# A change to a kernel

A Trainium2 kernel in raw Bass. Each change is traced through the code before it is run; then its result is given, and at the end why.

## The inputs

From the reference program:

~~~python
kernel_name = 'mk_recurrent_d1_jaxref_r4_b219f5'
_drawn_inputs = setup_inputs
def setup_inputs(seed: int=0):
    np.random.seed(seed)
    _w = jnp.asarray
    def _L0_attn_setup():
        import jax, jax.numpy as jnp
        import numpy as np
        BASE_THETA = 0.5
        K_DOP = 0.2
        K_NOR = 0.15
        K_SERO = 0.1
        DIM = 256
        key = jax.random.key(seed)
        ks = jax.random.split(key, 9)
        scale = 1.0 / np.sqrt(DIM)
        x = jax.random.normal(ks[0], (2, 512, DIM), dtype=jnp.float32)
        Wq = jax.random.normal(ks[1], (DIM, DIM), dtype=jnp.float32) * scale
        bq = jnp.zeros((DIM,), dtype=jnp.float32)
        Wk = jax.random.normal(ks[2], (DIM, DIM), dtype=jnp.float32) * scale
        bk = jnp.zeros((DIM,), dtype=jnp.float32)
        Wv = jax.random.normal(ks[3], (DIM, DIM), dtype=jnp.float32) * scale
        bv = jnp.zeros((DIM,), dtype=jnp.float32)
        Wo = jax.random.normal(ks[4], (DIM, DIM), dtype=jnp.float32) * scale
        bo = jnp.zeros((DIM,), dtype=jnp.float32)
        return {'x': x, 'Wq': Wq, 'bq': bq, 'Wk': Wk, 'bk': bk, 'Wv': Wv, 'bv': bv, 'Wo': Wo, 'bo': bo}
    _L0_attn_in = _L0_attn_setup()
    def _L0_ffn_setup():
        import jax, jax.numpy as jnp
        import numpy as np
        TOP_K = 2
        key = jax.random.key(seed)
        k1, k2, k3 = jax.random.split(key, 3)
        B, S, H, E = (4, 512, 256, 8)
        x = jax.random.normal(k1, (B, S, H), dtype=jnp.float32)
        gate_w = jax.random.normal(k2, (E, H), dtype=jnp.float32) / np.sqrt(H)
        gate_b = jnp.zeros((E,), dtype=jnp.float32)
        expert_w = jax.random.normal(k3, (E, H, H), dtype=jnp.float32) / np.sqrt(H)
        expert_b = jnp.zeros((E, H), dtype=jnp.float32)
        return {'x': x, 'gate_w': gate_w, 'gate_b': gate_b, 'expert_w': expert_w, 'expert_b': expert_b}
    _L0_ffn_in = _L0_ffn_setup()
    _d = {'L0_attn_x': _L0_attn_in['x'], 'L0_attn_Wq': _L0_attn_in['Wq'], 'L0_attn_bq': _L0_attn_in['bq'], 'L0_attn_Wk': _L0_attn_in['Wk'], 'L0_attn_bk': _L0_attn_in['bk'], 'L0_attn_Wv': _L0_attn_in['Wv'], 'L0_attn_bv': _L0_attn_in['bv'], 'L0_attn_Wo': _L0_attn_in['Wo'], 'L0_attn_bo': _L0_attn_in['bo'], 'L0_ffn_gate_w': _L0_ffn_in['gate_w'], 'L0_ffn_gate_b': _L0_ffn_in['gate_b'], 'L0_ffn_expert_w': _L0_ffn_in['expert_w'], 'L0_ffn_expert_b': _L0_ffn_in['expert_b']}
    _x0 = _d['L0_attn_x']
    _d['L0_attn_x'] = jax.random.normal(jax.random.fold_in(jax.random.key(seed), 1), (1, 4096, 256), dtype=_x0.dtype)
    del _x0
    return _d
def setup_inputs(seed=0):
    import zlib
    import numpy as np
    out = dict(_drawn_inputs(seed))
    spreads = {'L0_attn_bq': (0.0, 0.8),
     'L0_attn_bk': (0.0, 0.8),
     'L0_attn_bv': (0.0, 0.342),
     'L0_attn_bo': (0.0, 0.342),
     'L0_ffn_gate_b': (0.0, 0.8),
     'L0_ffn_expert_b': (0.0, 0.8)}
    factors = {}
    for name, (base, spread) in spreads.items():
        noise = np.random.default_rng([zlib.crc32(name.encode()), seed]).standard_normal(out[name].shape)
        drawn = base * np.exp(spread * noise) if base else spread * noise
        out[name] = jnp.asarray(drawn.astype(out[name].dtype))
    for name, factor in factors.items():
        out[name] = (out[name] * factor).astype(out[name].dtype)
    return out
~~~

## The kernel

This version passes the check below. Parts that the changes do not touch are left out, as marked.

~~~python
from contextlib import ExitStack
import concourse.bass as bass
from concourse import mybir
F32 = mybir.dt.float32
F32R = mybir.dt.float32r
I32 = mybir.dt.int32
U32 = mybir.dt.uint32
ALU = mybir.AluOpType
ACT = mybir.ActivationFunctionType
AX = mybir.AxisListType
P = 128
S = 4096
D = 256
KD = D // P
E = 8
NT = S // P
GT = 2
NG = NT // GT
GW = GT * P
BANK = 512
VG = D + E
EPS = 1e-5
RSQRT_MAGIC = float(0x5F3759DF)
BATCHES = (2, 3, 5, 6)
BEND = [sum(BATCHES[:n + 1]) for n in range(len(BATCHES))]
BT = max(BATCHES) * GT
UT = 2
UR = UT * P
NU = 2 * S // UR + E - 1
XBUF = 3
REGION = S + UR
SPARE = E - 1
XROWS = E * REGION + SPARE * UR
XPARTS = (4, 12, 16)
XEND = [sum(XPARTS[:n + 1]) for n in range(len(XPARTS))]
NB = S // GW
KPC = 4
CPB = NT // KPC
NS = NB * CPB
RING = 12
EXP_LAG = 10
SHIFT_LAG = 9
PV_LAG = 12
PBUF = 2
VW = D + 2
EARLY = 7
UNITS = (0, 0, 0, 0, 0, 20, 19)
def after(engine, semaphore, count):
    if count > 0:
        engine.wait_ge(semaphore, count)
class Steps:
    def __init__(self, engine, semaphore):
        self.engine, self.semaphore, self.n = engine, semaphore, 0
    def count(self, instruction):
        self.n += 1
        instruction.then_inc(self.semaphore, 1)
    def wait(self):
        self.engine.wait_ge(self.semaphore, self.n)
    def wait_for(self, instruction):
        self.count(instruction)
        self.wait()
def passes(hi, lo, moving_hi, moving_lo):
    return ((hi, moving_hi), (hi, moving_lo), (lo, moving_hi))
def build(nc, x, wq, wk, wv, wo_t, small, gate_0, expert_rows, expert_0, bo, out):
    xs_dram = nc.dram_tensor("expert_rows_scratch", [XROWS, D], F32).ap()
    ys_dram = nc.dram_tensor("expert_out_scratch", [NU * UR, D], F32).ap()
    xt_dram = nc.dram_tensor("xn_t_scratch", [NG, 2, P, KD, GW], F32).ap()
    x2, out2 = x[0], out[0]
    ctx = ExitStack()
    with ctx:
        def sb(name, shape, dt=F32, where=ctx, side="left"):
            return where.enter_context(nc.sbuf_tensor(name, shape, dt, side=side))
        def ps(name, shape, where):
            return where.enter_context(nc.psum_tensor(name, shape, F32))
        def sem(name):
            return ctx.enter_context(nc.semaphore(name))
        ident = sb("ident", [P, P])
        k_hi = sb("k_hi", [P, KD, S], F32R)
        k_lo = sb("k_lo", [P, KD, S], F32R)
        with ExitStack() as shared:
            wq_f = sb("wq_f", [P, KD, D], F32, shared)
            wk_f = sb("wk_f", [P, KD, D], F32, shared)
        xq = [(sb("xq_hi0", [P, KD, GW], F32R), sb("xq_lo0", [P, KD, GW], F32R))]
        slot = sb("slot", [P, NT, 2], U32)
        y_row = sb("y_row", [P, NT, 2], U32)
        weight = sb("weight", [P, NT, 2])
        k_ready, k_hi_done, k_lo_done, v_lo = map(sem, ("k_ready", "k_hi_done", "k_lo_done", "v_lo"))
        st_stored = [sem(f"st_stored{f}") for f in range(NG)]
        scattered = [sem(f"scattered{b}") for b in range(len(BATCHES))]
        ones_set, counted, weighted, slots_done = map(sem, ("ones_set", "counted", "weighted", "slots_done"))
        ffn = ExitStack()
        ew_hi = sb("ew_hi", [P, KD, E * D], F32R, ffn, "right")
        with ExitStack() as shared:
            ew = sb("ew", [P, KD, E * D], F32, shared, "right")
        ew_lo = sb("ew_lo", [P, KD, E * D], F32R, ffn, "right")
        idx = sb("idx", [P, NU], F32, ffn, "right")
        count = sb("count", [P, E], F32, ffn, "right")
        ends = sb("ends", [1, E], I32, ffn, "right")
        skip = sb("skip", [P, E], F32, ffn, "right")
        zeros = sb("zeros", [P, P], F32, ffn, "right")
        table = sb("table", [1, 2, NU], I32, ffn, "right")
        ew_low, padded = sem("ew_low"), sem("padded")
        phase12 = ExitStack()
        x_all = sb("x_all", [P, NT, D], F32, phase12, "right")
        a_hi = sb("a_hi", [P, KD, D], F32R, phase12, "right")
        a_lo = sb("a_lo", [P, KD, D], F32R, phase12, "right")
        vg_hi = sb("vg_hi", [P, KD, VG], F32R, phase12, "right")
        vg_lo = sb("vg_lo", [P, KD, VG], F32R, phase12, "right")
        ew0 = sb("ew0", [P, E * D], F32, phase12, "right")
        tri = sb("tri", [P, P], F32, phase12, "right")
        ones = sb("ones", [P, P], F32, phase12, "right")
        not0 = sb("not0", [P, 1], F32, phase12, "right")
        stats = sb("stats", [P, NT, 6], F32, phase12, "right")
        total = sb("total", [P, NT], F32, phase12, "right")
        spread = sb("spread", [P, NT], F32, phase12, "right")
        var = sb("var", [P, NT], F32, phase12, "right")
        newton = sb("newton", [P, NT], F32, phase12, "right")
        rstd = sb("rstd", [P, NT], F32, phase12, "right")
        shift = sb("shift", [P, NT], F32, phase12, "right")
        rev = sb("rev", [P, 1, E], F32, phase12, "right")
        logits = sb("logits", [P, NT, E], F32, phase12, "right")
        top1 = sb("top1", [P, BT, 1], F32, phase12, "right")
        top2 = sb("top2", [P, BT, 1], F32, phase12, "right")
        rank1 = sb("rank1", [P, BT, 1], F32, phase12, "right")
        rank2 = sb("rank2", [P, BT, 1], F32, phase12, "right")
        equal = sb("equal", [P, BT, E], F32, phase12, "right")
        rest = sb("rest", [P, BT, E], F32, phase12, "right")
# ... lines 128 to 132 left out
        before = sb("before", [P, 1, E], F32, phase12, "right")
        gexp = sb("gexp", [P, BT, E + 1], F32, phase12, "right")
        gsum = sb("gsum", [P, BT, 1], F32, phase12, "right")
        ginv = sb("ginv", [P, BT, 1], F32, phase12, "right")
        ps_x = ps("ps_x", [P, 2, KD, GW], phase12)
        ps_r = ps("ps_r", [P, BANK], phase12)
        ps_a = ps("ps_a", [P, KD, D], phase12)
        EW_PARTS = [(k, slice(h, h + E * D // 2)) for k in (1, 0) for h in (0, E * D // 2)]
# ... lines 141 to 149 left out
        def group(a, f):
            return a[:, :, f * GW:(f + 1) * GW]
        def xn_transposes(pe, f):
            pe.wait_ge(xn_ready, f + 1)
            after(pe, xt_lo, f - 1)
            for t in range(GT):
                for k in range(KD):
                    tr = nc.tensor.transpose(ps_x[:, f % 2, k, t * P:(t + 1) * P],
                                             x_all[:, f * GT + t, k * P:(k + 1) * P], ident[:])
            tr.then_inc(xt_ready, 1)
        def normalise(act, f):
            part = next(n for n, end in enumerate(XEND) if f * GT < end)
            act.wait_ge(ln_done[part], 1)
            for t in range(GT):
                tile = f * GT + t
                last = nc.scalar.activation(x_all[:, tile, 1:], x_all[:, tile, 1:], ACT.Identity,
                                            scale=rstd[:, tile:tile + 1], bias=shift[:, tile:tile + 1])
            last.then_inc(xn_ready, 1)
        def xn_high(act, f):
            act.wait_ge(xt_ready, f + 1)
            nc.scalar.copy(group(k_hi, f), ps_x[:, f % 2]).then_inc(xt_hi, 1)
        def xn_low(dve, f):
            dve.wait_ge(xt_hi, f + 1)
            nc.vector.tensor_tensor(group(k_lo, f), ps_x[:, f % 2], group(k_hi, f).bitcast(F32), ALU.subtract
                                    ).then_inc(xt_lo, 1)
        def statistics(dve, tiles):
            for tile in tiles:
                part = next(n for n, end in enumerate(XEND) if tile < end)
                dve.wait_ge(x_part[part], 16)
                nc.vector.bn_stats(stats[:, tile, :], x_all[:, tile, :]).then_inc(stats_done, 1)
        def layer_norm_terms(engine, unit, step, part, beside=None):
            tiles = slice(XEND[part] - XPARTS[part], XEND[part])
# ... lines 182 to 202 left out
        with nc.Block() as block:
            with ExitStack() as ph:
# ... lines 205 to 219 left out
                def load_x(engine, n):
                    tiles = slice(XEND[n] - XPARTS[n], XEND[n])
                    engine.dma_start(x_all[:, tiles, :], x2[tiles.start * P:tiles.stop * P, :].rearrange("(t p) d -> p t d", p=P)
                                     ).then_inc(x_part[n], 16)
                def rows(a):
                    return a.rearrange("(k p) n -> p k n", p=P)
                def less_first(unit, full, raw, col):
                    for k in range(KD):
                        unit.tensor_scalar(full[:, k, 1:], raw[:, k, 1:], raw[:, k, 0:1], None, ALU.subtract)
                    return unit.tensor_copy(full[:, :, 0:1], small_sb[:, :, E + col:E + col + 1])
                @block.sync
                def _(sp):
                    load_x(sp, 0)
                    sp.dma_start(wv_sb[:], rows(wv)).then_inc(v_in, 16)
                    sp.dma_start(wo_sb[:], rows(wo_t)).then_inc(o_in, 16)
                    load_x(sp, 1)
                    load_x(sp, 2)
                    sp.dma_start(wq_sb[:], rows(wq)).then_inc(qk_in, 16)
                    sp.dma_start(wk_sb[:], rows(wk)).then_inc(qk_in, 16)
                    sp.dma_start(ew0[:], expert_0.partition_broadcast(P)).then_inc(ew0_in, 16)
                    for k in (1, 0):
                        sp.dma_start(ew[:, k, :], expert_rows[k * P:(k + 1) * P, :]).then_inc(ew_in[k], 16)
                @block.gpsimd
                def _(pool):
                    nc.gpsimd.memset(ident[:], 0.0).then_inc(pool_const, 1)
                    nc.gpsimd.iota(idx_i[:], [[1, NU]], base=0, channel_multiplier=0).then_inc(pool_const, 1)
                    nc.gpsimd.memset(ones[:], 1.0).then_inc(pool_const, 1)
                    nc.gpsimd.memset(tri[:], 1.0).then_inc(pool_const, 1)
                    pool.wait_ge(pool_const, 4)
                    nc.gpsimd.affine_select(out=ident[:], in_=ident[:], compare_op=ALU.not_equal, fill=1.0, base=0,
                                            pattern=[[-1, P]], channel_multiplier=1).then_inc(pool_const, 1)
                    nc.gpsimd.affine_select(out=tri[:], in_=tri[:], compare_op=ALU.is_gt, fill=0.0, base=0,
                                            pattern=[[1, P]], channel_multiplier=-1).then_inc(pool_const, 1)
                    layer_norm_terms(pool, nc.gpsimd, Steps(pool, ln_steps[1]), 1)
# ... lines 254 to 268 left out
                def _(act):
                    act.dma_start(small_sb[:], small).then_inc(small_in, 16)
                    act.dma_start(gw0[:], gate_0.partition_broadcast(P)).then_inc(gate_in, 16)
                    act.dma_start(bo_sb[:], bo).then_inc(o_in, 16)
                    normalise(act, 0)
                    xn_high(act, 0)
                    normalise(act, 1)
                    act.wait_ge(v_product, 1)
                    nc.scalar.copy(vg_hi[:, :, 0:D], ps_b[:]).then_inc(v_high, 1)
                @block.vector
                def _(dve):
# ... lines 280 to 292 left out
                    def fold_values():
                        dve.wait_ge(v_in, 16)
                        dve.wait_ge(small_in, 16)
                        less_first(nc.vector, wv_f, wv_sb, 2).then_inc(v_folded, 1)
# ... lines 297 to 316 left out
            A_STEP = 11
            ENDS_STEP = NG + 3
            def load_queries(sp, j):
                after(sp, scores, CPB * (j - 1))
                for n, part in enumerate(xq[j % 2]):
                    sp.dma_start(part[:].bitcast(F32), xt_dram[j, n]).then_inc(xq_loaded[j % 2], 16)
            def ps_k(g):
                return ps_v[:, g // 2 % 2, g % 2].rearrange("p (k n) -> p k n", k=KD)
            @block.sync
            def _(sp):
                def pad(first_row):
                    sp.dma_start(xs_dram[first_row, :].rearrange("(p t) d -> p (t d)", t=UT).rearrange("p (c n) -> p c n", n=P),
                                 zeros[:].rearrange("p (o n) -> p o n", o=1).broadcast_to([P, UT * D // P, P])
                                 ).then_inc(padded, 16)
# ... lines 331 to 344 left out
            def _(pool):
                layer_norm_terms(pool, nc.gpsimd, Steps(pool, ln_steps[2]), 2)
                for b, end in enumerate(BEND):
# ... lines 348 to 358 left out
                    for tile in range((end - BATCHES[b]) * GT, end * GT):
                        for n in range(2):
                            pool.indirect_dma_start(xs_dram[:, :], bass.IndirectOffsetOnAxis(slot[:, tile, n:n + 1], 0),
                                                    x_all[:, tile, :], None).then_inc(scattered[b], 16)
            @block.tensor
            def _(pe):
# ... lines 365 to 387 left out
                def ranks(b):
                    n = BATCHES[b] * GT
                    pe.wait_ge(both_done, b + 1)
                    after(pe, cum_done, b)
                    out = ps_r[:, 0:BT * E].rearrange("p (t e) -> p t e", e=E)
                    nc.tensor.matmul(out[:, 0:n], ones[:], before[:].broadcast_to([P, n, E]), start=True, stop=False)
                    for back in range(1, n):
                        nc.tensor.matmul(out[:, 0:n], ones[:], both[:, BT - back:BT - back + n], start=False, stop=False)
                    nc.tensor.matmul(out[:, 0:n], tri[:], both[:, BT:BT + n], start=False, stop=True).then_inc(rank_ready, 1)
# ... lines 397 to 425 left out
            def _(act):
                def split_v(f):
                    act.wait_ge(vg_ready, f + 1)
                    nc.scalar.copy(vals[:, f * GT:(f + 1) * GT, 0:D], ps_v[:, f % 2, :, 0:D])
                    nc.scalar.copy(logits[:, f * GT:(f + 1) * GT, :], ps_v[:, f % 2, :, D:VG]).then_inc(v_hi, 1)
                def split_k(g):
                    act.wait_ge(k_ready, g + 1)
                    act.wait_ge(st_stored[g], 32)
                    nc.scalar.copy(group(k_hi, g), ps_k(g)).then_inc(k_hi_done, 1)
                def expert_high(n):
                    k, half = EW_PARTS[n]
                    act.wait_ge(ew_diff, n + 1)
                    nc.scalar.copy(ew_hi[:, k, half], ew[:, k, half]).then_inc(ew_high, 1)
                def gate_exp(b):
                    n = BATCHES[b] * GT
                    act.wait_ge(diff_ready, b + 1)
                    nc.scalar.activation(gexp[:, 0:n], gexp[:, 0:n], ACT.Exp).then_inc(gexp_ready, 1)
# ... lines 443 to 450 left out
                for f in range(2, 2 * NG):
# ... lines 452 to 457 left out
                    if f == A_STEP + 1:
                        act.wait_ge(a_product, 1)
                        nc.scalar.copy(a_hi[:], ps_a[:]).then_inc(a_high, 1)
                    if f < NG:
                        split_v(f)
# ... lines 463 to 469 left out
            def _(dve):
                gate = Steps(dve, gate_steps)
                def split_v(f):
                    dve.wait_ge(v_hi, f + 1)
                    nc.vector.tensor_tensor(vals[:, f * GT:(f + 1) * GT, VW:VW + D], ps_v[:, f % 2, :, 0:D],
                                            vals[:, f * GT:(f + 1) * GT, 0:D].bitcast(F32), ALU.subtract
                                            ).then_inc(v_lo, 1)
                def split_k(g):
                    dve.wait_ge(k_hi_done, g + 1)
                    nc.vector.tensor_tensor(group(k_lo, g), ps_k(g), group(k_hi, g).bitcast(F32), ALU.subtract
                                            ).then_inc(k_lo_done, 1)
                def expert_diff(n):
                    k, half = EW_PARTS[n]
                    dve.wait_ge(ew0_in, 16)
                    dve.wait_ge(ew_in[k], 16)
                    nc.vector.scalar_tensor_tensor(ew[:, k, half], ew0[:, half], not0[:] if k == 0 else -1.0, ew[:, k, half],
                                                   ALU.mult, ALU.add).then_inc(ew_diff, 1)
                def expert_low(n):
                    k, half = EW_PARTS[n]
                    dve.wait_ge(ew_high, n + 1)
                    nc.vector.tensor_tensor(ew_lo[:, k, half], ew[:, k, half], ew_hi[:, k, half].bitcast(F32),
                                            ALU.subtract).then_inc(ew_low, 1)
                def batch(b):
                    n = BATCHES[b] * GT
                    return n, slice(BEND[b] * GT - n, BEND[b] * GT)
                def pick_first(b):
                    n, tiles = batch(b)
                    dve.wait_ge(v_hi, BEND[b])
                    after(dve, diff_ready, b)
                    gate.wait_for(nc.vector.tensor_reduce(top1[:, 0:n], logits[:, tiles], AX.X, ALU.max))
# ... lines 500 to 532 left out
                def logit_diffs(b):
                    n, tiles = batch(b)
                    after(dve, weighted, b)
                    nc.vector.tensor_tensor(gexp[:, 0:n, E:], top2[:, 0:n], top1[:, 0:n], ALU.subtract)
                    nc.vector.tensor_tensor(gexp[:, 0:n, 0:E], logits[:, tiles], top1[:, 0:n].broadcast_to([P, n, E]),
                                            ALU.subtract).then_inc(diff_ready, 1)
                def gate_weights(b):
                    n, tiles = batch(b)
                    dve.wait_ge(gexp_ready, b + 1)
                    gate.wait_for(nc.vector.tensor_reduce(gsum[:, 0:n], gexp[:, 0:n, 0:E], AX.X, ALU.add))
                    gate.wait_for(nc.vector.reciprocal(ginv[:, 0:n], gsum[:, 0:n]))
                    nc.vector.tensor_scalar(weight[:, tiles, 0:1], ginv[:, 0:n], 0.5, None, ALU.mult)
                    nc.vector.scalar_tensor_tensor(weight[:, tiles, 1:2], gexp[:, 0:n, E:], 0.5, ginv[:, 0:n],
                                                   ALU.mult, ALU.mult).then_inc(weighted, 1)
# ... lines 547 to 557 left out
                for f in range(2, 2 * NG):
                    if f + 2 < NG:
                        xn_low(dve, f + 2)
                    if f in BEND[1:]:
                        pick_first(BEND.index(f))
                        pick_second(BEND.index(f))
                    if f - 1 in BEND[1:]:
                        slots(BEND.index(f - 1))
                    if f < NG:
                        split_v(f)
                    else:
                        split_k(f - NG)
                    if f - 1 in BEND[1:]:
                        logit_diffs(BEND.index(f - 1))
                    if f == A_STEP + 1:
                        dve.wait_ge(a_high, 1)
                        nc.vector.tensor_tensor(a_lo[:], ps_a[:], a_hi[:].bitcast(F32), ALU.subtract).then_inc(a_low, 1)
                    if f - 3 in BEND:
                        gate_weights(BEND.index(f - 3))
                    if f - NG - 1 in range(len(EW_PARTS)):
                        expert_diff(f - NG - 1)
                    if f - NG - 4 in range(len(EW_PARTS)):
                        expert_low(f - NG - 4)
                    if f == ENDS_STEP + 1:
                        dve.wait_ge(rank_ready, len(BATCHES) + 1)
                        nc.vector.tensor_copy(ends[:], ps_r[0:1, 0:E])
                        nc.vector.scalar_tensor_tensor(count[:], idx[:, 0:E], -float(REGION), ps_r[:, 0:E], ALU.mult, ALU.add
                                                       ).then_inc(counted, 1)
            phase12.close()
            att = ExitStack()
            th = sb("th", [P, KPC, GW], F32, att)
            zmax = sb("zmax", [P, KPC, GW], F32, att)
            ring = [sb(f"ring{n}", [P, KPC, GW], F32, att) for n in range(EARLY)]
            ps_s = ps("ps_s", [P, 2, KPC, GW], att)
            xr = sb("xr", [P, XBUF, UT, D], F32, ffn, "right")
            xt2_hi = sb("xt2_hi", [P, 2, KD, UR], F32R, ffn, "right")
            xt2_lo = sb("xt2_lo", [P, 2, KD, UR], F32R, ffn, "right")
            y_sb = sb("y_sb", [P, 2, UT, D], F32, ffn, "right")
            ffn_ps = ExitStack()
            ps_t = ps("ps_t", [P, 2, KD, UR], ffn_ps)
            ps_y = ps("ps_y", [P, 2, UT, D], ffn_ps)
            th_done, a_done, c_done, tz_done, b_done = map(sem, ("th_done", "a_done", "c_done", "tz_done", "b_done"))
            table_steps, table_ready = sem("table_steps"), sem("table_ready")
            xr_loaded = [sem(f"xr_loaded{n}") for n in range(XBUF)]
            y_stored = [sem("y_stored0"), sem("y_stored1")]
            t_ready, t_hi, t_lo, y_ready, y_out = map(sem, ("t_ready", "t_hi", "t_lo", "y_ready", "y_out"))
            TABLE_STEP = 2
            UEND = [sum(UNITS[:n + 1]) for n in range(EARLY)]
            def units(s):
                return range(UEND[s] - UNITS[s], UEND[s])
            third = ps_y[:].rearrange("p a t d -> p (a t) d")
            UNITS_FROM = next(s for s in range(EARLY) if UNITS[s])
            assert UNITS_FROM == 5
            def chunk_ps(s):
                return third if s in (1, 4) else ps_s[:, {2: 1, 3: 0}.get(s, s % 2)]
            def score(s):
                j, c = s // CPB, s % CPB
                for kt in range(KPC):
                    key = slice((c * KPC + kt) * P, (c * KPC + kt + 1) * P)
                    n = 0
                    for k in range(KD):
                        for left, right in passes(k_hi[:, k, key], k_lo[:, k, key],
                                                  xq[j % 2][0][:, k, :], xq[j % 2][1][:, k, :]):
                            mm = nc.tensor.matmul(chunk_ps(s)[:, kt, :], left, right, start=n == 0, stop=n == 3 * KD - 1)
                            n += 1
                mm.then_inc(scores, 1)
            def tanh_half(act, s):
                act.wait_ge(scores, s + 1)
                after(act, a_done, s)
                nc.scalar.activation(th[:], chunk_ps(s), ACT.Tanh, scale=0.5).then_inc(th_done, 1)
            def tanh_full(act, s):
                act.wait_ge(a_done, s + 1)
                nc.scalar.activation(chunk_ps(s), chunk_ps(s), ACT.Tanh).then_inc(tz_done, 1)
            def running_max(dve, s):
                dve.wait_ge(th_done, s + 1)
                if s % CPB == 0:
                    nc.vector.tensor_scalar(zmax[:], chunk_ps(s), 0.0, None, ALU.max).then_inc(c_done, 1)
                else:
                    dve.wait_ge(c_done, s)
                    nc.vector.scalar_tensor_tensor(zmax[:], chunk_ps(s), 0.0, zmax[:], ALU.max, ALU.max).then_inc(c_done, 1)
            def add_relu(s):
                nc.vector.scalar_tensor_tensor(ring[s % RING][:], chunk_ps(s), 0.0, th[:], ALU.max, ALU.add).then_inc(a_done, 1)
            def theta(dve, s):
                dve.wait_ge(tz_done, s + 1)
                er = ring[s % RING]
                nc.vector.scalar_tensor_tensor(er[:], chunk_ps(s), 1.5, er[:], ALU.mult, ALU.add).then_inc(b_done, 1)
            @block.sync
            def _(sp):
                def load_unit(u):
                    after(sp, t_ready, u - XBUF + 1)
                    row = sp.value_load(table[0:1, 0, u:u + 1], min_val=0, max_val=XROWS - UR)
                    sp.dma_start(xr[:, u % XBUF].rearrange("p t d -> p (t d)"),
                                 xs_dram[bass.ds(row, UR), :].rearrange("(p t) d -> p (t d)", t=UT)
                                 ).then_inc(xr_loaded[u % XBUF], 16)
                for f in range(NG):
                    sp.wait_ge(st_stored[f], 32)
# ... lines 654 to 661 left out
            def _(pe):
                def transposes(u):
                    pe.wait_ge(xr_loaded[u % XBUF], 16 * (u // XBUF + 1))
                    after(pe, t_lo, u - 1)
                    for t in range(UT):
                        for k in range(KD):
                            tr = nc.tensor.transpose(ps_t[:, u % 2, k, t * P:(t + 1) * P],
                                                     xr[:, u % XBUF, t, k * P:(k + 1) * P], ident[:])
                    tr.then_inc(t_ready, 1)
                def experts(u, col):
                    pe.wait_ge(t_lo, u + 1)
                    after(pe, y_out, u - 1)
                    for t in range(UT):
                        n = 0
                        for k in range(KD):
                            hi, lo = (a[:, u % 2, k, t * P:(t + 1) * P] for a in (xt2_hi, xt2_lo))
                            for left, right in passes(hi, lo, *(w[:, k, bass.ds(col, D)] for w in (ew_hi, ew_lo))):
                                mm = nc.tensor.matmul(ps_y[:, u % 2, t, :], left, right, start=n == 0, stop=n == 3 * KD - 1)
                                n += 1
                    mm.then_inc(y_ready, 1)
# ... lines 682 to 684 left out
                pe.wait_ge(counted, 1)
                for s in range(EARLY):
                    after(pe, b_done, {2: 0, 3: 1, 4: 2, 5: 3, 6: 4}.get(s, 0))
                    score(s)
                    for u in units(s):
                        if u == 0:
                            pe.wait_ge(table_ready, 1)
                            transposes(0)
                            pe.wait_ge(b_done, UNITS_FROM)
                        col = pe.value_load(table[0:1, 1, u:u + 1], min_val=0, max_val=(E - 1) * D)
                        if u + 1 < NU:
                            transposes(u + 1)
                        experts(u, col)
            @block.scalar
            def _(act):
                def split(u):
                    act.wait_ge(t_ready, u + 1)
                    after(act, y_ready, u - 1)
                    nc.scalar.copy(xt2_hi[:, u % 2], ps_t[:, u % 2]).then_inc(t_hi, 1)
                def evict(u):
                    act.wait_ge(y_ready, u + 1)
                    after(act, y_stored[u % 2], 16 * (u // 2))
                    nc.scalar.copy(y_sb[:, u % 2], ps_y[:, u % 2]).then_inc(y_out, 1)
                def store_unit(u):
                    act.wait_ge(y_out, u + 1)
                    act.dma_start(ys_dram[u * UR:(u + 1) * UR, :].rearrange("(p t) d -> p t d", t=UT), y_sb[:, u % 2]
                                  ).then_inc(y_stored[u % 2], 16)
                act.wait_ge(weighted, len(BATCHES))
                for s in range(EARLY):
                    if s < UNITS_FROM:
                        tanh_half(act, s)
                    if 1 <= s <= UNITS_FROM:
                        tanh_full(act, s - 1)
                    for n, u in enumerate(units(s)):
                        if u == 0:
                            split(0)
                        if u + 1 < NU:
                            split(u + 1)
                        if n == 0:
                            tanh_half(act, s)
                        if n == 2:
                            tanh_full(act, s)
                        if u > 0:
                            evict(u - 1)
                            store_unit(u - 1)
                evict(NU - 1)
                store_unit(NU - 1)
            @block.vector
            def _(dve):
                step = Steps(dve, table_steps)
                def low(u):
                    dve.wait_ge(t_hi, u + 1)
                    nc.vector.tensor_tensor(xt2_lo[:, u % 2], ps_t[:, u % 2], xt2_hi[:, u % 2].bitcast(F32), ALU.subtract
                                            ).then_inc(t_lo, 1)
                room, room2 = (ring[n][:].rearrange("p k q -> p (k q)") for n in (TABLE_STEP + 1, EARLY - 1))
                tiles, last, bound = room[:, 896:904], room[:, 904:912], room[:, 920:936]
                most = S // UR
                def across(a, n, m):
                    return a.rearrange("p (n o) -> p n o", o=1).broadcast_to([P, n, m])
                def down(a, n, m):
                    return a.rearrange("p (o m) -> p o m", o=1).broadcast_to([P, n, m])
                def unit_table():
                    passed = room[:, 0:NU * E].rearrange("p (i e) -> p i e", e=E)
                    full = room[:, 512:640].rearrange("p (e m) -> p e m", e=E)
                    upto = room[:, 640:704].rearrange("p (e f) -> p e f", e=E)
                    expert, row = room[:, 704:704 + NU], room[:, 768:768 + NU]
                    dve.wait_ge(counted, 1)
                    nc.vector.tensor_tensor(upto, across(idx[:, 0:E], E, E), down(idx[:, 0:E], E, E), ALU.is_ge)
                    step.wait_for(nc.vector.tensor_scalar(bound, idx[:, 0:most], float(UR), None, ALU.mult))
                    step.wait_for(nc.vector.tensor_tensor(full, across(count[:], E, most), down(bound, E, most), ALU.is_gt))
                    step.wait_for(nc.vector.tensor_reduce(tiles, full, AX.X, ALU.add))
                    nc.vector.tensor_scalar(skip[:], tiles, -float(UR), float(REGION), ALU.mult, ALU.add)
                    step.wait_for(nc.vector.tensor_tensor(upto, upto, down(tiles, E, E), ALU.mult))
                    step.wait_for(nc.vector.tensor_reduce(last, upto, AX.X, ALU.add))
                    step.wait_for(nc.vector.tensor_tensor(passed, across(idx[:], NU, E), down(last, NU, E), ALU.is_ge))
                    step.wait_for(nc.vector.tensor_reduce(expert, passed, AX.X, ALU.add))
                    nc.vector.tensor_scalar(expert, expert, float(E - 1), float(D), ALU.min, ALU.mult)
                    step.wait_for(nc.vector.tensor_tensor(passed, passed, down(skip[:], NU, E), ALU.mult))
                    step.wait_for(nc.vector.tensor_reduce(row, passed, AX.X, ALU.add))
                    step.wait_for(nc.vector.scalar_tensor_tensor(row, idx[:], float(UR), row, ALU.mult, ALU.add))
                    nc.vector.tensor_copy(table[:, 0, :], row[0:1])
                    nc.vector.tensor_copy(table[:, 1, :], expert[0:1]).then_inc(table_ready, 1)
                    dve.wait_ge(table_ready, 1)
                def result_rows():
                    pairs = NT * 2
                    passed = room2[:, 0:pairs * E].rearrange("p (i e) -> p i e", e=E)
                    row, skipped, region = room2[:, 512:576], room2[:, 576:640], room2[:, 640:648]
                    nc.vector.tensor_copy(row, slot[:].rearrange("p t n -> p (t n)"))
                    step.wait_for(nc.vector.tensor_scalar(region, idx[:, 0:E], float(REGION), float(REGION), ALU.mult, ALU.add))
                    step.wait_for(nc.vector.tensor_tensor(passed, across(row, pairs, E), down(region, pairs, E), ALU.is_ge))
                    step.wait_for(nc.vector.tensor_tensor(passed, passed, down(skip[:], pairs, E), ALU.mult))
                    step.wait_for(nc.vector.tensor_reduce(skipped, passed, AX.X, ALU.add))
                    step.wait_for(nc.vector.tensor_tensor(y_row[:].rearrange("p t n -> p (t n)"), row, skipped, ALU.subtract))
                def rows_gone(b):
                    dve.wait_ge(scattered[b], 16 * 2 * GT * BATCHES[b])
                for s in range(EARLY):
                    if 3 <= s:
                        rows_gone(min(s - 3, 2))
                    if s < UNITS_FROM:
                        running_max(dve, s)
                        add_relu(s)
                    if 1 <= s <= UNITS_FROM:
                        theta(dve, s - 1)
                    if s == TABLE_STEP:
                        rows_gone(0)
                        unit_table()
                    for n, u in enumerate(units(s)):
                        if u == 6:
                            rows_gone(2)
                            result_rows()
                        if u == 0:
                            low(0)
                        if u + 1 < NU:
                            low(u + 1)
                        if n == 0:
                            running_max(dve, s)
                        if n == 1:
                            add_relu(s)
                        if n == 3:
                            theta(dve, s)
            ffn_ps.close()
            ffn.close()
            with ExitStack() as ph:
                yg = sb("yg", [P, GT, 2, D], F32, ph)
                x_in3 = sb("x_in3", [P, 2, D], F32, ph)
                xq.append((sb("xq_hi1", [P, KD, GW], F32R, ph), sb("xq_lo1", [P, KD, GW], F32R, ph)))
                top_z = sb("top_z", [P, 2, 1, GW], F32, ph)
                p_hi = sb("p_hi", [P, PBUF, KPC, GW], F32R, ph)
                p_lo = sb("p_lo", [P, PBUF, KPC, GW], F32R, ph)
                zfold = sb("zfold", [P, GW], F32, ph)
                row_max = sb("row_max", [P, 2, 1], F32, ph)
                rinv = sb("rinv", [P, 2, 1], F32, ph)
                ring += [sb(f"ring{n}", [P, KPC, GW], F32, ph) for n in range(EARLY, RING)]
                ps_m = ps("ps_m", [P, 2, GW], ph)
                ps_w = ps("ps_w", [P, 2, D], ph)
                ps_o = ps("ps_o", [P, 2, BANK], ph)
                x_loaded, out_stored = [sem("x_loaded0"), sem("x_loaded1")], [sem("out_stored0"), sem("out_stored1")]
                yg_loaded = [sem("yg_loaded0"), sem("yg_loaded1")]
                folded, zt_ready, max_done, top_ready, top_done = map(sem, ("folded", "zt_ready", "max_done", "top_ready", "top_done"))
                d_done, exp_done, p_hi_done, p_lo_done, pv_done = map(sem, ("d_done", "exp_done", "p_hi_done", "p_lo_done", "pv_done"))
                d_last, p_lo_last = sem("d_last"), sem("p_lo_last")
                y1_done, mix_done, tanh_done, g_done = map(sem, ("y1_done", "mix_done", "tanh_done", "g_done"))
                rinv_done, gated, att_done = map(sem, ("rinv_done", "gated", "att_done"))
                LAST = NS - CPB
                LOW_LAST = LAST - 2
                last_o = ps_s[:, 0].rearrange("p k n -> p (k n)").rearrange("p (q n) -> p q n", q=GT)
                q_done = sem("q_done")
                def gather_step(j, q, n):
                    return CPB * j + PV_LAG + GT * q + n
                def scale_step(j, q):
                    return CPB * j + PV_LAG + 3 + q
                @block.sync
                def _(sp):
                    def load_x_rows(i):
                        par = i % 2
                        after(sp, out_stored[par], 16 * (i // 2))
                        sp.dma_start(x_in3[:, par], x2[i * P:(i + 1) * P, :]).then_inc(x_loaded[par], 16)
                    def store_out(i):
                        par = i % 2
                        sp.wait_ge(att_done, i + 1)
                        sp.dma_start(out2[i * P:(i + 1) * P, :], x_in3[:, par]).then_inc(out_stored[par], 16)
                    for par in range(2):
                        sp.wait_ge(y_stored[par], 16 * ((NU + 1 - par) // 2))
                    sp.wait_ge(y_out, NU)
                    load_queries(sp, 1)
                    sp.wait_ge(scores, EARLY + 1)
                    load_x_rows(0)
                    load_x_rows(1)
                    for j in range(NB):
                        if j + 2 < NB:
                            load_queries(sp, j + 2)
                        if j >= 1:
                            for i in (2 * j - 2, 2 * j - 1):
                                store_out(i)
                                load_x_rows(i + 2)
                    for i in (NT - 2, NT - 1):
                        store_out(i)
                    for par in range(2):
                        sp.wait_ge(out_stored[par], 16 * NT // 2)
                @block.tensor
                def _(pe):
                    def weigh(s):
                        j, c, buf = s // CPB, s % CPB, s % PBUF
# ... lines 868 to 873 left out
                        for q in range(GT):
# ... lines 875 to 877 left out
                            row = slice(q * P, (q + 1) * P)
                            for kt in range(KPC):
                                v = vals[:, c * KPC + kt, :]
                                hi, lo = p_hi[:, buf, kt, row], p_lo[:, buf, kt, row]
                                begin, end = c == 0 and kt == 0, c == CPB - 1 and kt == KPC - 1
                                nc.tensor.matmul(o[:, 0:VW], hi, v[:, 0:VW], start=begin, stop=False, skip_group_check=True)
                                nc.tensor.matmul(o[:, 0:D], hi, v[:, VW:VW + D], start=False, stop=False, skip_group_check=True)
                                mm = nc.tensor.matmul(o[:, 0:VW], lo, v[:, 0:VW], start=False, stop=end, skip_group_check=True)
                            if s == NS - 1:
                                mm.then_inc(q_done, 1)
                        if s < NS - 1:
                            mm.then_inc(pv_done, 1)
                    def maxima(j):
                        pe.wait_ge(folded, j)
                        for q in range(GT):
                            mm = nc.tensor.transpose(ps_m[:, 0, q * P:(q + 1) * P], zfold[:, q * P:(q + 1) * P], ident[:])
                        mm.then_inc(zt_ready, 1)
                    pe.wait_ge(ones_set, 1)
                    for s in range(EARLY, NS + PV_LAG):
                        j, c = s // CPB, s % CPB
                        if s < NS:
# ... lines 899 to 915 left out
                def _(act):
                    def weigh_first(j, q):
                        i = GT * j + q
                        act.wait_ge(yg_loaded[q], 32 * (j + 1))
                        after(act, g_done, i)
                        nc.scalar.activation(ps_w[:, 0], yg[:, q, 0], ACT.Identity, scale=weight[:, i, 0:1]).then_inc(y1_done, 1)
                    def shift_rows(j):
                        act.wait_ge(top_ready, j)
                        after(act, d_done, CPB * (j - 2))
                        nc.scalar.copy(top_z[:, (j - 1) % 2, 0, :], ps_m[:, 1, :]).then_inc(top_done, 1)
                    def gate_tanh(i):
                        act.wait_ge(mix_done, i + 1)
                        nc.scalar.activation(ps_w[:, 1], yg[:, i % GT, 1], ACT.Tanh).then_inc(tanh_done, 1)
                    for s in range(EARLY, NS + PV_LAG):
# ... lines 930 to 935 left out
                        if 0 <= e < NS:
# ... lines 937 to 945 left out
                            after(act, pv_done, e - PBUF + 1)
                            nc.scalar.copy(p_hi[:, e % PBUF], er[:]).then_inc(p_hi_done, 1)
                        if s < NS:
                            tanh_full(act, s)
# ... lines 950 to 955 left out
                def _(dve):
                    def mix(i):
                        dve.wait_ge(y1_done, i + 1)
                        g = yg[:, i % GT, 1]
                        nc.vector.scalar_tensor_tensor(g, g, weight[:, i, 1:2], ps_w[:, 0], ALU.mult, ALU.add).then_inc(mix_done, 1)
                    def gate(i):
                        dve.wait_ge(tanh_done, i + 1)
                        g = yg[:, i % GT, 1]
                        nc.vector.scalar_tensor_tensor(g, ps_w[:, 1], 1.0, g, ALU.add, ALU.mult).then_inc(g_done, 1)
# ... lines 965 to 987 left out
                    def shift_last(d):
                        dve.wait_ge(top_done, NB)
                        dve.wait_ge(b_done, d + 1)
                        nc.vector.tensor_tensor(ring[d % RING][:], ring[d % RING][:],
                                                top_z[:, (NB - 1) % 2].broadcast_to([P, KPC, GW]), ALU.subtract
                                                ).then_inc(d_last, 1)
                    def low_last(e):
                        dve.wait_ge(p_hi_done, e + 1)
                        dve.wait_ge(pv_done, e - PBUF + 1)
                        nc.vector.tensor_tensor(p_lo[:, e % PBUF], ring[e % RING][:], p_hi[:, e % PBUF].bitcast(F32), ALU.subtract
                                                ).then_inc(p_lo_last, 1)
                    for s in range(EARLY, NS + PV_LAG):
                        j, c = s // CPB, s % CPB
                        for q in range(GT):
                            if (s - scale_step(0, q) - 1) % CPB == 0 and s > scale_step(0, q):
                                mix(GT * ((s - scale_step(0, q) - 1) // CPB) + q)
                        if c == 0 and j <= NB:
                            dve.wait_ge(zt_ready, j)
                            nc.vector.tensor_reduce(row_max[:], ps_m[:, 0].rearrange("p (q n) -> p q n", q=GT), AX.X, ALU.max
                                                    ).then_inc(max_done, 1)
                        if LAST <= s - SHIFT_LAG < NS:
                            shift_last(s - SHIFT_LAG)
                        if LOW_LAST <= s - EXP_LAG < NS:
                            low_last(s - EXP_LAG)
                        if s < NS:
                            running_max(dve, s)
                            after(dve, p_lo_done, s - RING + 1)
                            add_relu(s)
                            if c == CPB - 1:
                                dve.wait_ge(c_done, s + 1)
                                after(dve, zt_ready, j)
                                nc.vector.tensor_reduce(zfold[:], zmax[:].rearrange("p k q -> p q k"), AX.X, ALU.max
                                                        ).then_inc(folded, 1)
                        for q in range(GT):
                            if (s - scale_step(0, q) - 1) % CPB == 0 and s > scale_step(0, q):
                                gate(GT * ((s - scale_step(0, q) - 1) // CPB) + q)
                        if s >= PV_LAG and (s - PV_LAG) % CPB == CPB - 1:
                            if s - PV_LAG < NS - 1:
                                outputs((s - PV_LAG) // CPB)
                            else:
                                last_outputs()
                        if s < NS:
                            theta(dve, s)
                @block.gpsimd
                def _(pool):
                    def gather(j, q, n):
                        i = GT * j + q
                        if j == 0:
                            for par in range(2):
                                pool.wait_ge(y_stored[par], 16 * ((NU + 1 - par) // 2))
                        after(pool, att_done, GT * (j - 1) + q + 1)
                        pool.indirect_dma_start(yg[:, q, n, :], None, ys_dram[:, :],
                                                bass.IndirectOffsetOnAxis(y_row[:, i, n:n + 1], 0)).then_inc(yg_loaded[q], 16)
                    for s in range(EARLY, NS + PV_LAG):
                        d, e = s - SHIFT_LAG, s - EXP_LAG
                        if 0 <= d < LAST:
                            pool.wait_ge(top_done, d // CPB + 1)
                            pool.wait_ge(b_done, d + 1)
                            nc.gpsimd.tensor_tensor(ring[d % RING][:], ring[d % RING][:],
                                                    top_z[:, d // CPB % 2].broadcast_to([P, KPC, GW]), ALU.subtract
                                                    ).then_inc(d_done, 1)
                        if 0 <= e < LOW_LAST:
                            pool.wait_ge(p_hi_done, e + 1)
                            after(pool, pv_done, e - PBUF + 1)
                            nc.gpsimd.tensor_tensor(p_lo[:, e % PBUF], ring[e % RING][:], p_hi[:, e % PBUF].bitcast(F32), ALU.subtract
                                                    ).then_inc(p_lo_done, 1)
                        for q in range(GT):
# ... lines 1055 to 1060 left out
def kernel(**inputs):
# ... lines 1062 to 1064 left out
    def given(name):
        return np.asarray(inputs[name])
# ... lines 1067 to 1084 left out
    for name, a in arrays.items():
        a = np.ascontiguousarray(a)
        feeds[f"in_{name}"] = a
        args.append(nc.dram_tensor(f"in_{name}", a.shape, mybir.dt.from_np(a.dtype), kind="ExternalInput").ap())
    out = nc.dram_tensor("out_y", [1, S, D], F32, kind="ExternalOutput").ap()
# ... lines 1090 to 1093 left out
~~~

## The check

Each version is built for the chip and then run in the instruction-level simulator with its race detector on. The run must end, and the outputs must be finite and agree with the reference within bounds. A version can fail by a data race, a semaphore race, a deadlock, NaN or inf, wrong values, a read of memory that it has not written, or a refusal by the build. The simulator fills memory that was never written with NaN and refuses most reads of bytes that still belong to an earlier tile.

## Change 1, to the kernel above

~~~diff
--- before.py
+++ after.py
@@ -89,6 +89,13 @@
         scattered = [sem(f"scattered{b}") for b in range(len(BATCHES))]
         ones_set, counted, weighted, slots_done = map(sem, ("ones_set", "counted", "weighted", "slots_done"))
         ffn = ExitStack()
+        with ExitStack() as shared:
+            ew0 = sb("ew0", [P, E * D], F32, shared, "right")
+        with ExitStack() as shared:
+            xr = sb("xr", [P, XBUF, UT, D], F32, shared, "right")
+            y_sb0 = sb("y_sb0", [P, UT, D], F32, shared, "right")
+        xq.append((sb("xq_hi1", [P, KD, GW], F32R, ctx, "right"), sb("xq_lo1", [P, KD, GW], F32R, ctx, "right")))
+        sb("behind_queries", [P, E * D - 2 * KD * GW], F32, ffn, "right")
         ew_hi = sb("ew_hi", [P, KD, E * D], F32R, ffn, "right")
         with ExitStack() as shared:
             ew = sb("ew", [P, KD, E * D], F32, shared, "right")
@@ -106,7 +113,6 @@
         a_lo = sb("a_lo", [P, KD, D], F32R, phase12, "right")
         vg_hi = sb("vg_hi", [P, KD, VG], F32R, phase12, "right")
         vg_lo = sb("vg_lo", [P, KD, VG], F32R, phase12, "right")
-        ew0 = sb("ew0", [P, E * D], F32, phase12, "right")
         tri = sb("tri", [P, P], F32, phase12, "right")
         ones = sb("ones", [P, P], F32, phase12, "right")
         not0 = sb("not0", [P, 1], F32, phase12, "right")
@@ -589,10 +595,9 @@
             zmax = sb("zmax", [P, KPC, GW], F32, att)
             ring = [sb(f"ring{n}", [P, KPC, GW], F32, att) for n in range(EARLY)]
             ps_s = ps("ps_s", [P, 2, KPC, GW], att)
-            xr = sb("xr", [P, XBUF, UT, D], F32, ffn, "right")
             xt2_hi = sb("xt2_hi", [P, 2, KD, UR], F32R, ffn, "right")
             xt2_lo = sb("xt2_lo", [P, 2, KD, UR], F32R, ffn, "right")
-            y_sb = sb("y_sb", [P, 2, UT, D], F32, ffn, "right")
+            y_sb = [y_sb0, sb("y_sb1", [P, UT, D], F32, ffn, "right")]
             ffn_ps = ExitStack()
             ps_t = ps("ps_t", [P, 2, KD, UR], ffn_ps)
             ps_y = ps("ps_y", [P, 2, UT, D], ffn_ps)
@@ -704,10 +709,10 @@
                 def evict(u):
                     act.wait_ge(y_ready, u + 1)
                     after(act, y_stored[u % 2], 16 * (u // 2))
-                    nc.scalar.copy(y_sb[:, u % 2], ps_y[:, u % 2]).then_inc(y_out, 1)
+                    nc.scalar.copy(y_sb[u % 2][:], ps_y[:, u % 2]).then_inc(y_out, 1)
                 def store_unit(u):
                     act.wait_ge(y_out, u + 1)
-                    act.dma_start(ys_dram[u * UR:(u + 1) * UR, :].rearrange("(p t) d -> p t d", t=UT), y_sb[:, u % 2]
+                    act.dma_start(ys_dram[u * UR:(u + 1) * UR, :].rearrange("(p t) d -> p t d", t=UT), y_sb[u % 2][:]
                                   ).then_inc(y_stored[u % 2], 16)
                 act.wait_ge(weighted, len(BATCHES))
                 for s in range(EARLY):
@@ -777,20 +782,21 @@
                     step.wait_for(nc.vector.tensor_tensor(y_row[:].rearrange("p t n -> p (t n)"), row, skipped, ALU.subtract))
                 def rows_gone(b):
                     dve.wait_ge(scattered[b], 16 * 2 * GT * BATCHES[b])
+                def batch_of(tile):
+                    return next(b for b, end in enumerate(BEND) if tile < end * GT)
                 for s in range(EARLY):
-                    if 3 <= s:
-                        rows_gone(min(s - 3, 2))
+                    rows_gone(batch_of(KPC * s + KPC - 1))
                     if s < UNITS_FROM:
                         running_max(dve, s)
                         add_relu(s)
                     if 1 <= s <= UNITS_FROM:
                         theta(dve, s - 1)
                     if s == TABLE_STEP:
-                        rows_gone(0)
+                        rows_gone(batch_of(KPC * (s + 1) + KPC - 1))
                         unit_table()
                     for n, u in enumerate(units(s)):
                         if u == 6:
-                            rows_gone(2)
+                            rows_gone(batch_of(KPC * EARLY - 1))
                             result_rows()
                         if u == 0:
                             low(0)
@@ -807,7 +813,6 @@
             with ExitStack() as ph:
                 yg = sb("yg", [P, GT, 2, D], F32, ph)
                 x_in3 = sb("x_in3", [P, 2, D], F32, ph)
-                xq.append((sb("xq_hi1", [P, KD, GW], F32R, ph), sb("xq_lo1", [P, KD, GW], F32R, ph)))
                 top_z = sb("top_z", [P, 2, 1, GW], F32, ph)
                 p_hi = sb("p_hi", [P, PBUF, KPC, GW], F32R, ph)
                 p_lo = sb("p_lo", [P, PBUF, KPC, GW], F32R, ph)
@@ -843,10 +848,11 @@
                         par = i % 2
                         sp.wait_ge(att_done, i + 1)
                         sp.dma_start(out2[i * P:(i + 1) * P, :], x_in3[:, par]).then_inc(out_stored[par], 16)
+                    sp.wait_ge(t_ready, NU)
+                    load_queries(sp, 1)
                     for par in range(2):
                         sp.wait_ge(y_stored[par], 16 * ((NU + 1 - par) // 2))
                     sp.wait_ge(y_out, NU)
-                    load_queries(sp, 1)
                     sp.wait_ge(scores, EARLY + 1)
                     load_x_rows(0)
                     load_x_rows(1)
@@ -1012,6 +1018,9 @@
                         if s < NS:
                             running_max(dve, s)
                             after(dve, p_lo_done, s - RING + 1)
+                            if s == RING - 1:
+                                for par in range(2):
+                                    dve.wait_ge(y_stored[par], 16 * ((NU + 1 - par) // 2))
                             add_relu(s)
                             if c == CPB - 1:
                                 dve.wait_ge(c_done, s + 1)
~~~

### Trace

1. The hunks in order.
 - Allocation: `ew0` moves to the top of the right side in a closed scope. `xr` and `y_sb0` reuse its bytes, then `xq_hi1`/`xq_lo1` (in `ctx`), then the filler `behind_queries` (in `ffn`).
 - `ew0` leaves `phase12`.
 - `xr` leaves the later `ffn` group; `y_sb` becomes the list `[y_sb0, y_sb1]`.
 - `evict`/`store_unit` index that list.
 - `rows_gone` is called for every `s` with `batch_of(...)`.
 - `xq.append` leaves `ph`.
 - SP waits `t_ready` for NU, then loads queries 1, before the `y_stored` waits.
 - DVE waits on `y_stored` at `s == RING - 1`.

2. Sizes of the shared block, per partition. `ew0` is 2048·4 = 8192 B. `xr` is 3·2·256·4 = 6144 B and `y_sb0` is 2048 B, together 8192. `xq_hi1` and `xq_lo1` are 2048 B each and the filler is (2048−1024)·4 = 4096 B, again 8192. With T the top, `xr` is T−6144..T: slot 0 lowest, slot 1 at T−4096, slot 2 at T−2048. `xq_hi1` therefore lies on slot 2, `xq_lo1` on slot 1, and the filler on slot 0 and `y_sb0`. Using a handle whose scope has closed is the existing `ew`/`ew_lo` form. `ffn` closes from the bottom up to the filler, and the two `ctx` tensors above it stay allocated.

3. Space. In phase 1/2 the same 8192 B only changes place. In the unit phase, old `xr` + `y_sb` was 6144 + 4096 = 10240, and new block + `y_sb1` is 8192 + 2048 = 10240. In the last phase 4096 B move from left to right. No peak grows.

4. Can `xr` or `y_sb0` be written while `ew0` is still read? The only reader is `expert_diff`, which increments `ew_diff`. ACT's `expert_high(n)` waits `ew_diff` n+1 before incrementing `ew_high`, and DVE's `expert_low(n)` waits `ew_high` n+1. All four diffs have thus completed before DVE reaches `unit_table`. `load_unit` needs the table values, written before `table_ready`. The SP lines just before its first call are partly left out, so that one wait is unseen, but the shown address read has the same need. `y_sb0` is written by ACT, which already waited on `ew_diff`. These reads are finished first.

5. `x_all` falls 8192 B, i.e. eight tiles of 1024 B, relative to the left tensors, whose addresses are fixed. Which ring slots now cover rows still being scattered? The old guards admitted ring3 over at most tiles 0–3 and ring4 over at most batch 1. If ring3 ended no higher than tile 3, the shifted ring1 ends no higher than tile 3 and ring s no higher than tile 4(s−1)+3. The new call uses tile 4s+3, one ring more generous. `BEND*GT` is 4, 10, 20, 32, so for s = 0..6 tiles 3, 7, 11, 15, 19, 23, 27 give batches 0, 1, 2, 2, 2, 3, 3. Under that bound ring0 ends at or below `x_all`'s base, and `th` and `zmax` lie lower still, so ACT's unguarded `th` write at s=0 touches no row.

6. Early uses of later rings: `unit_table` writes ring3 at s=2, preceded by `batch_of(15)` = 2. `result_rows` writes ring6, preceded by `batch_of(27)` = 3. Batch 3 expects 16·2·2·6 = 384, which is 12 tiles times two DMAs times 16. Both scratch writes are guarded.

7. Could the earlier waits hang DVE? `slots(b)` ran on DVE in phase 2, last at f = 17, and the scatters are Pool DMAs issued after that. Some Pool lines there are left out, but nothing printed makes a scatter depend on a phase-3 DVE step. The wait at s=0 only delays.

8. ring0 and ring1 now lie over `vg_*` and `a_*` where `ew0` was. Their readers are PE matmuls of phase 2. DVE's `add_relu(0)` follows `th_done`, which follows `scores`; the Trainium skill's TensorE page says matmuls complete in program order, so those reads are over.

9. Right tensors over `x_all`: `xt2_hi` covers tiles 28–31, `xt2_lo` 24–27, `y_sb1` 22–23, all batch 3. Previously `xr` covered rows and its load was ordered behind the scatters; now `xt2` is first. `split(0)` needs `t_ready`, which needs a unit load of `xs_dram`, which must itself follow the scatters. DVE also waits for batch 3 at s=5 before `low(0)`. Ordered.

10. SP's moved load. `t_ready` gets one increment per `transposes(u)`; `UNITS` is 20 + 19 = 39 and NU = 2·4096/256 + 7 = 39, so waiting for 39 can be met. It means every read of `xr`, and hence every load into it, is complete. `load_queries(sp, 1)` calls `after(sp, scores, 0)`, no wait, and writes slots 1 and 2 only. `y_sb0` and `y_sb1` lie elsewhere, so doing it before `y_stored` is harmless. The readers begin at score 8 and `xq_loaded[1]` still counts 32 for the pair. In-flight stores of outputs do not meet these bytes.

11. The last phase: offsets from `y_sb1`'s base, with G ≥ 0 the free gap below it. Right tensors: `y_sb1` 0–2048, `xt2_lo` –6144, `xt2_hi` –10240, small ones (160+32+32+32+512+320 = 1088) –11328, `ew_lo` –27712, `ew_hi` –44096, `y_sb0` –46144, `xr` slot 0 –48192, then the queries. Left tensors, all minus G: `yg` 0–4096, `x_in3` –6144, `top_z` –8192, `p_hi` –16384, `p_lo` –24576, `zfold` –25600, the two small ones –25664, ring7 –29760, ring8 –33856, ring9 –37952, ring10 –42048, ring11 –46144. Only ring11 can reach `y_sb0`, and it stops short of slot 0 and the queries.

12. Who orders each overlap? `yg` and `x_in3` come after both `y_stored` totals (20·16 and 19·16), so `y_sb1` is free. `top_z` and `p_hi` are ACT writes after `evict(38)`, which waited for `y_ready` 39, so PE has finished with `xt2` and the weights. `top_z` would meet `y_sb1` only for G above 4096. Taking `vals` as 32·514·4 = 65792 B on the left, the left end is 173568 and the right total 52288; 229376 − 225856 leaves 3520 at most, so no meeting. Rings 7–10 follow `th_done`, itself after ACT's `y_ready` wait. ring11's first writer is `add_relu(11)`.

13. Is the new DVE wait in the right place? RING = 12, so `s == 11` precedes exactly that `add_relu`; `running_max` before it writes `zmax`. It waits for all stores, which ACT issued without needing DVE beyond unit 38. The slot is safe and no cycle forms.

14. Operands: `y_sb[u % 2][:]` is [P,2,256], matching `ps_y[:, u % 2]` and the DMA view. A ScalarE copy from PSUM to SBUF is legal.

15. Weighing: no fault remains on the printed lines. The riskiest new access is the query load over `xr` slots 1–2, closed by `sp.wait_ge(t_ready, NU)`; next is ring11 over `y_sb0`, closed by the added `y_stored` waits. The left-out SP waits before the first unit load are the residual doubt. The version is expected to pass.

Verdict before the run: it passes the check (chance of passing: 88 in 100).

### Result

The version passed the check. It also gave the right result on a Trainium2 chip.

## Why change 1 passed

A near version failed with a data race:

~~~text
RaceCondition: Single-core race (core 0)
WRITE(ring11) without proper synchronization with prior op READ(y_sb0) that updates y_stored0 to 320, but this WRITE only waited on y_stored0 >= 304. The prior op is SDMA packets on HWDGE queue of Activation (qActDynamicHW) engines 0,1,2,3,4,5,6,7,8,9,10,11,12,13,14,15 (#41 on engine 0).
Prior Instruction I-4583 : ACT DMACopy wait:S[y_out]>=39 out=[dt.float32@expert_out_scratch_set+2490368:[[512, 128], [1, 512]]] in=[dt.float32@y_sb0_set:[[512, 128], [1, 512]]] queue=qActDynamicHW mode=Copy oob_is_err=True cce_op=AluOpType.bypass single_packet=False ant_dge_precooked=True  update:S[y_stored0]+=16
[cut]
~~~

From that version to this one:

~~~diff
--- before.py
+++ after.py
@@ -1019,4 +1019,7 @@
                             running_max(dve, s)
                             after(dve, p_lo_done, s - RING + 1)
+                            if s == RING - 1:
+                                for par in range(2):
+                                    dve.wait_ge(y_stored[par], 16 * ((NU + 1 - par) // 2))
                             add_relu(s)
                             if c == CPB - 1:
~~~

The weakest place is `ring11`, whose bytes overlap `y_sb0`, the source of the even units' output stores. Those stores are DMAs issued by ACT, and nothing DVE otherwise waits on before `add_relu(11)` includes the last one. ACT's `evict(38)` waits `after(act, y_stored[u % 2], 16 * (u // 2))`, that is 304, which covers the 19 even stores before unit 38. `store_unit(38)` then brings the count to 20·16 = 320.

The near version's message shows exactly this pair: `WRITE(ring11)` against `READ(y_sb0)`, needing 320 but ordered only behind `y_stored0 >= 304`. The blamed DMA writes at offset 2490368 = 38·65536, so it is unit 38's store. The two versions differ only by the DVE loop under `if s == RING - 1:`, which waits `16 * ((NU + 1 - par) // 2)`: 320 for parity 0 and 304 for parity 1. It stands directly before `add_relu(11)`, the first write to `ring11`. SP's own `y_stored` waits order SP's work, not this DVE write.

The deciding rule is that a compute engine may overwrite the buffer read by the last DMA on ACT's queue only once it is ordered behind that DMA's full count. The race detector enforces it for this pair, and the Trainium skill's DMA page says only the full increment shows completion.

The trace in hindsight. The forecast was right. Steps 11 to 13 decided it: step 11 places `ring11` on `y_sb0`, step 12 names `add_relu(11)` as its first writer, and step 13 finds the wait directly before it. The near run confirms the overlap. With step 11's sums it also puts the gap G below 2048 bytes, within the stated bound of 3520. Step 8 is incomplete where it names only PE matmuls as the readers: DVE's `nc.vector.tensor_tensor(a_lo[:], ps_a[:], a_hi[:].bitcast(F32), ALU.subtract)` also reads `a_hi`, earlier on the same engine that writes `ring0` and `ring1`. Steps 4 and 9 rest on left-out SP lines before the first unit load, step 7 on left-out Pool lines, and step 12's `vals` size is an assumption. The pass reports no race or hang at those places in the simulator, and the chip run gave the right result.

To carry over. When a buffer that feeds output DMAs is moved under a later tensor, find that tensor's first writer and check that its engine is ordered behind the full count of the last DMA, not just the count a buffer-recycling wait reached.
